# A change to a kernel

A Trainium2 kernel in raw Bass. Each change is traced through the code before it is run; then its result is given, and at the end why.

## The inputs

From the reference program:

~~~python
kernel_name = 'mk_recurrent_d2_jaxref_r8_50f9f7'
~~~

The reference program's inputs, by name, type and shape:

~~~text
L0_attn_x: float32 [8, 256, 256]
L0_attn_W_qkv: float32 [256, 768]
L0_attn_W_o: float32 [256, 256]
L0_ffn_W1: float32 [1024, 256]
L0_ffn_W2: float32 [256, 1024]
L0_ffn_W3: float32 [1024, 256]
L1_attn_wq: float32 [2048, 256]
L1_attn_wk: float32 [2048, 256]
L1_attn_wv: float32 [2048, 256]
L1_attn_wo: float32 [256, 2048]
L1_attn_q_norm_w: float32 [128]
L1_attn_k_norm_w: float32 [128]
L1_attn_rope_cos: float32 [256, 64]
L1_attn_rope_sin: float32 [256, 64]
L1_ffn_gate_w: float32 [16, 256]
L1_ffn_gate_b: float32 [16]
L1_ffn_w1_shared: float32 [256, 176]
L1_ffn_w2_shared: float32 [176, 256]
L1_ffn_w3_shared: float32 [256, 176]
L1_ffn_w1_routed: float32 [16, 256, 176]
L1_ffn_w2_routed: float32 [16, 176, 256]
L1_ffn_w3_routed: float32 [16, 256, 176]
~~~

## The kernel

This version passes the check below. Parts that the changes do not touch are left out, as marked.

~~~python
import concourse.bass as bass
from concourse import mybir
from contextlib import ExitStack
F32 = mybir.dt.float32
F32R = mybir.dt.float32r
BF16 = mybir.dt.bfloat16
ALU = mybir.AluOpType
ACT = mybir.ActivationFunctionType
AX = mybir.AxisListType
P = 128
NB, T, D = 8, 256, 256
TT, KD = T // P, D // P
NT = NB * TT
# ... lines 14 to 18 left out
FF = 1024
NJ = FF // P
H1, E1 = 16, 128
NU = H1 // 2
CAP = 50.0
NE, TOPK, HE = 16, 4, 176
NR = NE * HE // P
NC = NR + 2
NBLK, BLK = 4, 512
LN_EPS, RMS_EPS = 1e-5, 1e-6
def build(nc, x, pack_qk, pack_vo, pack_w1, pack_w3, pack_w2, pack_attn, pack_moe, gate_b, q_norm, k_norm,
          rope_cosT, rope_sinT, ident_c, hadamard_c, tri_add_c, tri_mul_c, alibi_q_c, alibi_k_c, head_mask_c, before_c, out):
    ctx = ExitStack()
    with ctx:
        def sem(name):
            return ctx.enter_context(nc.semaphore(name))
        def sb(name, shape, dt=F32, stack=ctx):
            return stack.enter_context(nc.sbuf_tensor(name, shape, dt))
        banks = [ctx.enter_context(nc.psum_tensor(f"bank{i}", [P, 512], F32)) for i in range(2)]
        trio = ctx.enter_context(nc.psum_tensor("trio", [P, 3, 512], F32))
        more = ctx.enter_context(nc.psum_tensor("more", [P, 3, 512], F32))
        xs_all = sb("x_all", [P, NT, D])
        probT = sb("probT", [P, NB * T], F32R)
        ident = sb("ident", [P, P])
        raw = sb("raw", [P, 2, 2048])
# ... lines 44 to 47 left out
        def sa(name, shape, dt=F32):
            return sb(name, shape, dt, a_stack)
        wqk_h, wqk_l = sa("wqk_h", [P, KD, NG * P], F32R), sa("wqk_l", [P, KD, NG * P], F32R)
        w1_h, w1_l = sa("w1_h", [P, KD, FF], F32R), sa("w1_l", [P, KD, FF], F32R)
        w3_h, w3_l = sa("w3_h", [P, KD, FF], F32R), sa("w3_l", [P, KD, FF], F32R)
        w2_h, w2_l = sa("w2_h", [P, NJ, D], F32R), sa("w2_l", [P, NJ, D], F32R)
        w2_a = sa("w2_a", [P, NJ * D])
# ... lines 55 to 58 left out
        st0, mv0, ve0, rs0 = sa("st0", [P, TT, 6]), sa("mv0", [P, TT, 2]), sa("ve0", [P, TT]), sa("rs0", [P, TT])
        xn0 = sa("xn0", [P, TT, D])
        xT0h, xT0l = sa("xT0h", [P, KD, T], F32R), sa("xT0l", [P, KD, T], F32R)
        qT0h, qT0l = sa("qT0h", [P, NG, T], F32R), sa("qT0l", [P, NG, T], F32R)
        kT0 = sa("kT0", [P, 2, T])
        kT0h, kT0l = sa("kT0h", [P, NG, T], F32R), sa("kT0l", [P, NG, T], F32R)
        kz0h, kz0l = sa("kz0h", [P, 2, GH, T], F32R), sa("kz0l", [P, 2, GH, T], F32R)
        v0 = sa("v0", [P, TT, H0, E0 + 1])
        nmax = sa("nmax", [P, NG, 2, GH])
        pex = sa("pex", [P, 3, GH, P])
        pT0 = sa("pT0", [P, 3, GH, P])
        rden0 = sa("rden0", [P, NG, TT, GH])
        y0 = sa("y0", [P, TT, D])
        th0, hid = sa("th0", [P, 2, T]), sa("hid", [P, 2, T])
        hid_h, hid_l = sa("hid_h", [P, 4, T], F32R), sa("hid_l", [P, 4, T], F32R)
        wvo_h, wvo_l = sa("wvo_h", [P, 1280], F32R), sa("wvo_l", [P, 1280], F32R)
        gate_bias, before = sa("gate_bias", [P, NE]), sa("before", [P, NE, NE])
        st1, mv1, ve1, rs1 = sa("st1", [P, TT, 6]), sa("mv1", [P, TT, 2]), sa("ve1", [P, TT]), sa("rs1", [P, TT])
        waited = sa("waited", [P, 1])
        xn1 = sa("xn1", [P, TT, D])
        yT0h, yT0l = sa("yT0h", [P, KD, T], F32R), sa("yT0l", [P, KD, T], F32R)
        s0 = sa("s0", [P, TT, D])
        gate0 = sa("gate0", [P, TT, D])
        xT1h_c, xT1l_c = sa("xT1h_c", [P, KD, T], F32R), sa("xT1l_c", [P, KD, T], F32R)
        lgT = sa("lgT", [P, T])
        r_th, r_sc = sa("r_th", [P, TT, NE]), sa("r_sc", [P, TT, NE])
        r_gt, r_ge = sa("r_gt", [P, TT, NE, NE]), sa("r_ge", [P, TT, NE, NE])
        r_rank, r_w = sa("r_rank", [P, TT, NE]), sa("r_w", [P, TT, NE])
        r_sum, r_p = sa("r_sum", [P, TT]), sa("r_p", [P, TT, NE])
        r_split = sa("r_split", [P, TT, P], F32R)
        a_stack.close()
        b_stack = ExitStack()
        def sbb(name, shape, dt=F32):
            return sb(name, shape, dt, b_stack)
# ... lines 93 to 98 stand in the diff
        qn = sbb("qn", [P, 2, TT, 2, E1])
        ssq, msq, rstd = sbb("ssq", [P, 2, TT, 4]), sbb("msq", [P, 2, 8]), sbb("rstd", [P, 2, 8])
        v1 = sbb("v1", [P, 4, TT, 2, E1 + 1])
        qT1, kT1 = sbb("qT1", [P, 2, 2, T]), sbb("kT1", [P, 2, 2, T])
        pT1 = sbb("pT1", [P, 2, 2, 3 * P])
        rden1 = sbb("rden1", [P, 2, TT, 2])
# ... lines 105 to 113 stand in the diff
        th_o, g_o = sb("th_o", [P, KD, BLK]), sb("g_o", [P, KD, BLK])
        xT1_dram = nc.dram_tensor("xT1_scratch", [2, NB, P, KD * T], F32).ap()
        x0_loaded, x_loaded, consts_loaded = sem("x0_loaded"), sem("x_loaded"), sem("consts_loaded")
        ident_loaded, w2_loaded = sem("ident_loaded"), sem("w2_loaded")
# ... lines 118 to 125 left out
        xT1_ps, lgT_ps, lg_ps, probT_ps = (sem(n) for n in ("xT1_ps", "lgT_ps", "lg_ps", "probT_ps"))
        xT0h_sb, v0_sb, exp0, pT0_sb, yT0h_sb, s0_sb, th0_sb, hidh_sb = (sem(n) for n in (
            "xT0h_sb", "v0_sb", "exp0", "pT0_sb", "yT0h_sb", "s0_sb", "th0_sb", "hidh_sb"))
        thf_sb, xT1h_sb, lgT_sb, rth_sb, probT_sb = (sem(n) for n in (
            "thf_sb", "xT1h_sb", "lgT_sb", "rth_sb", "probT_sb"))
        kT0_sb, kT0h_sb, kT0l_sb, qT0h_sb, qT0l_sb, kz0h_sb, kz0l_sb, alibi_hi, alibi_lo, xT1_stored = (sem(n) for n in (
# ... lines 132 to 137 left out
        rden0_sb, y0_sb, yT0l_sb, gf_sb, sgf_sb, x1_sb, route, split_sb = (sem(n) for n in (
            "rden0_sb", "y0_sb", "yT0l_sb", "gf_sb", "sgf_sb", "x1_sb", "route", "split_sb"))
        split_hi = sem("split_hi")
# ... lines 141 to 145 left out
        kT1_sb, rden1_sb, y1_sb, yT1l_sb, acc1, bw_lo, v1_ones = (sem(n) for n in (
            "kT1_sb", "rden1_sb", "y1_sb", "yT1l_sb", "acc1", "bw_lo", "v1_ones"))
        up1_ps, gate_ps, prob_ps, down1_ps, gT_ps = (sem(n) for n in ("up1_ps", "gate_ps", "prob_ps", "down1_ps", "gT_ps"))
        h3_sb, u_sb, th1_sb, wu_sb, z1_sb, z1h_sb, z1l_sb, acc_sb = (sem(n) for n in (
            "h3_sb", "u_sb", "th1_sb", "wu_sb", "z1_sb", "z1h_sb", "z1l_sb", "acc_sb"))
        cw_hi, cw_lo, rows_made, tho_sb, go_sb, so_sb, o_sb_made = (sem(n) for n in (
            "cw_hi", "cw_lo", "rows_made", "tho_sb", "go_sb", "so_sb", "o_sb_made"))
        N_CONST = 12
        def after(eng, s, value):
            if isinstance(value, int) and value <= 0:
                return
            eng.wait_ge(s, value)
        A_LOADS, C_PAIRS = 4, NC // 2
# ... lines 159 to 167 left out
        def _(sp):
            sp.dma_start(xs_all[:, 0:TT, :], x[0].rearrange("(t p) d -> p t d", p=P)).then_inc(x0_loaded, 16)
            sp.dma_start(ident[:], ident_c).then_inc(ident_loaded, 16)
            sp.dma_start(raw[:, 0, 0:KD * NG * P], pack_qk).then_inc(raw_loaded[0], 16)
            sp.dma_start(raw[:, 1, 0:1280], pack_vo).then_inc(raw_loaded[1], 16)
            for dst, src in ((head_mask, head_mask_c), (tri_add32, tri_add_c),
                             (hadamard, hadamard_c), (tri_mul, tri_mul_c), (before, before_c)):
# ... lines 175 to 177 left out
            sp.dma_start(gate_bias[:], gate_b.partition_broadcast(P)).then_inc(consts_loaded, 16)
            sp.dma_start(norm_w[:, 0:1], q_norm).then_inc(consts_loaded, 16)
# ... lines 180 to 194 stand in the diff
            sp.wait_ge(wa_hi, 4)
            sp.wait_ge(wa_lo, 4)
            sp.wait_ge(fw_lo, 1)
            for n in range(2):
                sp.dma_start(raw[:, (A_LOADS + n) % 2, :], pack_attn[n]).then_inc(raw_loaded[(A_LOADS + n) % 2], 16)
            def store_norm(b):
                sp.wait_ge(xT1l_sb, b + 1)
                for s, part in enumerate((xT1h_c, xT1l_c)):
                    sp.dma_start(xT1_dram[s, bass.ds(b, 1)].rearrange("a p n -> p (a n)"),
                                 part[:].bitcast(F32).rearrange("p k t -> p (k t)")).then_inc(xT1_stored, 16)
            def load_norm(b):
                sp.wait_ge(xT1_stored, 32 * (b + 1) if b == NB - 1 else 32 * (NB - 1))
# ... lines 207 to 216 left out
            with sp.Fori(0, NU // 2 - 1) as w:
                for n in range(2):
                    sp.wait_ge(bw_hi, 4 * (2 * w + n + 1))
                    sp.wait_ge(bw_lo, 4 * (2 * w + n + 1))
                    half = (A_LOADS + n) % 2
                    sp.dma_start(raw[:, half, :], pack_attn[bass.ds(2 * w + n + 2, 1)].rearrange("a p n -> p (a n)"))\
                      .then_inc(raw_loaded[half], 16)
            for n in range(2):
                sp.wait_ge(bw_hi, 4 * (NU - 1 + n))
                sp.wait_ge(bw_lo, 4 * (NU - 1 + n))
                half = (A_LOADS + NU + n) % 2
                sp.dma_start(raw[:, half, 0:1792], pack_moe[n]).then_inc(raw_loaded[half], 16)
            with sp.Fori(0, C_PAIRS // 2 - 1) as w:
                for n in range(2):
# ... lines 231 to 233 left out
                    half = (A_LOADS + NU + n) % 2
# ... lines 235 to 243 left out
        def _(pe):
# ... lines 245 to 321 left out
            def logits_T(b, n=0):
                pe.wait_ge(xT1l_sb, b + 1)
                gate = [w[:, 1024:1280].rearrange("p (k e) -> p k e", k=KD) for w in (wvo_h, wvo_l)]
# ... lines 325 to 333 left out
            def route_T(b, n=0):
                pe.wait_ge(split_sb, b + 1)
                for t in range(TT):
                    last = pe.transpose(banks[n][:, t * P:(t + 1) * P], r_split[:, t, :].bitcast(F32), ident[:])
                last.then_inc(probT_ps, 1)
# ... lines 339 to 356 left out
            def queries_keys(b, pair):
                o = banks[1][:, :].rearrange("p (g t) -> p g t", g=2)
                for n in range(2):
                    c = slice((2 * pair + n) * P, (2 * pair + n + 1) * P)
                    for k in range(KD):
                        last = three(o[:, n, :], wqk_h[:, k, c], wqk_l[:, k, c], xT0h[:, k, :], xT0l[:, k, :],
                                     k == 0, k == KD - 1)
                last.then_inc(qk0_ps, 1)
# ... lines 365 to 482 left out
            def project_qk(n, i, tt):
                b, par = i % NB, (i // NB) % 2
# ... lines 485 to 491 left out
            def project_v(n, i):
                b, par = i % NB, (i // NB) % 2
# ... lines 494 to 546 left out
            def project_o(n, i):
                par, r = (i // NB) % 2, i % 2
# ... lines 549 to 558 left out
            def unit_pair(w, first):
                for i in range(2 * NB):
# ... lines 561 to 568 left out
                    project_qk(n, i, 0)
                    after(pe, acc1, n - 3)
                    if first and i == 1:
# ... lines 572 to 579 stand in the diff
                        if not first or i >= 3:
                            pe.wait_ge(yT1l_sb, n - 2)
                        if first and i == 1:
# ... lines 583 to 597 left out
                    if not first or i >= 2:
                        pe.wait_ge(qT1_sb, n)
# ... lines 600 to 605 stand in the diff
            n = NU * NB
            pe.wait_ge(yT1l_sb, n - 2)
            transposes_qk(n - 1, -1)
            mix1(n - 2, -2)
            pe.wait_ge(acc1, n - 3)
# ... lines 611 to 614 left out
            pe.wait_ge(acc1, n - 2)
# ... lines 616 to 619 left out
            pe.wait_ge(acc1, n - 1)
# ... lines 621 to 623 left out
            bp = [trio[:, 2, :], more[:, 0, :]]
            bo = [more[:, 1, :], more[:, 2, :]]
            def hidden_up(m, i):
                par, blk, c, r = (i // 8) % 2, (i % 8) // 2, i % 2, i % 2
# ... lines 628 to 636 left out
            def spread_probs(m, i):
                par, blk, c, r = (i // 8) % 2, (i % 8) // 2, i % 2, i % 2
# ... lines 639 to 641 left out
            def hidden_down(m, i):
                par, c, r = (i // 8) % 2, i % 2, i % 2
# ... lines 644 to 651 left out
            def four_chunks(w, first, final):
                for i in range(16):
                    m = 16 * w + i
                    shared = final and i >= 8
                    if i % 8 == 0:
                        pe.wait_ge(cw_lo, 3 * (2 * w + i // 8 + 1))
                        if not shared:
                            pe.wait_ge(rows_made, 2 * w + i // 8 + 1)
                    hidden_up(m, i)
                    if not shared:
# ... lines 662 to 667 stand in the diff
                four_chunks(w, False, False)
            four_chunks(NC // 4 - 1, False, True)
# ... lines 670 to 687 stand in the diff
            act.activation(wqk_h[:].rearrange("p k c -> p (k c)"), raw[:, 0, 0:KD * NG * P], ACT.Copy).then_inc(wa_hi, 1)
            def norm_T0(b):
                act.wait_ge(xT0_ps, b + 1)
                act.activation(xT0h[:].rearrange("p k t -> p (k t)"), banks[0][:, :], ACT.Copy).then_inc(xT0h_sb, 1)
            def queries_keys(b, pair):
                act.wait_ge(qk0_ps, 2 * b + pair + 1)
                after(act, kT0l_sb, 2 * b + pair)
                act.activation(kT0[0:GR, :, :].rearrange("p g t -> p (g t)"), banks[1][GR:2 * GR, :], ACT.Copy)\
                   .then_inc(kT0_sb, 1)
                after(act, s0_ps, 4 * (b - 1) + 2 * pair + 2)
                act.activation(qT0h[0:GR, 2 * pair:2 * pair + 2, :].rearrange("p g t -> p (g t)"),
                               banks[1][0:GR, :], ACT.Copy).then_inc(qT0h_sb, 1)
                act.wait_ge(kT0_sb, 2 * b + pair + 1)
                act.activation(kT0h[0:GR, 2 * pair:2 * pair + 2, :], kT0[0:GR, :, :], ACT.Copy).then_inc(kT0h_sb, 1)
# ... lines 702 to 741 left out
            def logits_tanh(b):
                act.wait_ge(lg_ps, b + 1)
                o = banks[1][:, 0:TT * P].rearrange("p (t e) -> p t e", t=TT)
                act.activation(r_th[:], o[:, :, 0:NE], ACT.Tanh, scale=0.5).then_inc(rth_sb, 1)
            def route_T(b, n=0):
                act.wait_ge(probT_ps, b + 1)
                act.activation(probT[:, bass.ds(b * T, T)], banks[n][:, 0:T], ACT.Copy).then_inc(probT_sb, 1)
            def project_out(b):
                act.wait_ge(o0_ps, b + 1)
                after(act, x1_sb, b)
                act.activation(s0[:].rearrange("p t d -> p (t d)"), banks[0][:, :], ACT.Copy).then_inc(s0_sb, 1)
            def ffn_hi(n, w):
                raw_ready(act, n)
                act.activation(w[:].rearrange("p k c -> p (k c)"), raw[:, n % 2, :], ACT.Copy).then_inc(wa_hi, 1)
            def batch(b, first, final):
                t = b - 1
                if not first:
                    gate_out(t)
                queries_keys(b, 0)
# ... lines 761 to 774 stand in the diff
                               ACT.Copy).then_inc(v0_sb, 1)
                if first:
                    ffn_hi(3, w3_h)
# ... lines 778 to 789 left out
                if first:
                    act.wait_ge(fw_step, 6)
                    act.activation(w2_h[:].rearrange("p j d -> p (j d)"), raw[:, 1, :], ACT.Copy).then_inc(fw_hi, 1)
# ... lines 793 to 795 left out
                if first:
                    for i in range(4):
                        act.wait_ge(fw_done, i + 1)
                        act.activation(w2_h[:, 2 * i:2 * i + 2, :].rearrange("p j d -> p (j d)"), banks[i % 2][:, :],
                                       ACT.Copy, scale=0.5 * float(FF) ** -0.5).then_inc(w2_hi, 1)
# ... lines 801 to 827 left out
            act.activation(wvo_h[:], raw[:, 1, 0:1280], ACT.Copy).then_inc(wa_hi, 1)
# ... lines 829 to 834 left out
            def unit_hi(v, par, q):
                raw_half = (A_LOADS + par) % 2
                if q == 0:
                    act.wait_ge(raw_loaded[raw_half], (v - par) * 8 + 16 * ((A_LOADS + par) // 2 + 1))
                    after(act, o1_ps, NB * (v - 1))
                c = slice(512 * q, 512 * q + 512)
                act.activation(bw_h[:, par, c], raw[:, raw_half, c], ACT.Copy).then_inc(bw_hi, 1)
            def scores_exp(n, i):
                r = i % 2
                act.wait_ge(s1_ps, n + 1)
                act.wait_ge(rstd_sb, n + 1)
                for h in range(2):
                    act.activation(pT1[:, r, h, 0:T], trio[:, 0, h * T:(h + 1) * T], ACT.Tanh,
                                   scale=rstd[:, r, 2 + h:3 + h])
                    last = act.activation(pT1[:, r, h, T:T + P], trio[:, 1, h * P:(h + 1) * P], ACT.Tanh,
                                          scale=rstd[:, r, 6 + h:7 + h])
                last.then_inc(tanh1, 1)
            def step(n, i, first, last_unit, next_unit):
                def live(lag):
                    return not first or i >= lag
                for tt in range(TT):
                    act.wait_ge(qk1_ps, 2 * n + tt + 1)
                    if tt == 0:
# ... lines 858 to 864 stand in the diff
                    act.wait_ge(v1_ones, 1)
                act.activation(v1[:, i % 4, :, :, 0:E1], banks[0][:, :].rearrange("p (t h e) -> p t h e", t=TT, h=2),
# ... lines 867 to 869 left out
                if live(1):
                    key_query(n - 1, i - 1)
                    if first and i == 1:
                        logits_T(t, 1)
                    scores_exp(n - 1, i - 1)
                    if first and i == 1:
                        logits_tanh(t)
                if live(2):
                    out_hi(n - 2, i - 2)
                if live(1):
                    numerators(n - 1, i - 1)
                if not last_unit and 3 <= i % NB < 7:
                    unit_hi(next_unit, (i // NB + 1) % 2, i % NB - 3)
            def key_query(n, i):
                act.wait_ge(qT1_ps, n + 1)
                act.activation(qT1[:, i % 2, :, :].rearrange("p h t -> p (h t)"), trio[:, 2, :], ACT.Copy)\
                   .then_inc(qT1_sb, 1)
            def numerators(n, i):
                act.wait_ge(tanh1, n + 1)
                p = pT1[:, i % 2, :, :].rearrange("p h t -> p (h t)")
                act.activation(p, p, ACT.Exp, scale=CAP).then_inc(exp1, 1)
            def out_hi(n, i):
                act.wait_ge(yT1_ps, n + 1)
                after(act, o1_ps, n - 1)
                act.activation(yT1h[:, i % 2, :, :].rearrange("p h t -> p (h t)"), trio[:, 2, :], ACT.Copy)\
                   .then_inc(yT1h_sb, 1)
            def unit_pair(w, first, final):
                for i in range(2 * NB):
                    step(2 * NB * w + i, i, first, final and i >= NB, 2 * w + i // NB + 1)
            for q in range(4):
                unit_hi(0, 0, q)
            project_out(t)
            unit_pair(0, True, False)
# ... lines 903 to 914 stand in the diff
                    act.wait_ge(raw_loaded[raw_half], (p - par) * 8 + 16 * ((A_LOADS + NU + par) // 2 + 1))
                    after(act, down1_ps, 8 * (p - 1))
                c = slice(512 * q, 512 * q + 512)
                act.activation(cw_h[:, par, c], raw[:, raw_half, c], ACT.Copy).then_inc(cw_hi, 1)
# ... lines 919 to 924 stand in the diff
                after(act, z1_sb, m - 1)
                act.activation(h3[:, r, :], trio[:, r, :], ACT.Copy).then_inc(h3_sb, 1)
                if shared:
                    act.wait_ge(up1_ps, m + 1)
                    act.activation(th1[:, r, :], banks[r][:, :], ACT.Tanh, scale=0.5).then_inc(th1_sb, 1)
                else:
                    act.wait_ge(u_sb, m + 1)
                    act.activation(th1[:, r, :], u[:, r, :], ACT.Tanh, scale=0.5).then_inc(th1_sb, 1)
# ... lines 933 to 935 left out
            def four_chunks(w, final):
                for i in range(16):
                    expert_step(16 * w + i, i, final and i >= 8)
                    if 3 <= i % 8 < 6 and not (final and i >= 8):
                        p, par = 2 * w + i // 8 + 1, (i // 8 + 1) % 2
# ... lines 941 to 958 stand in the diff
                return xs_all[:, bass.ds(2 * b + t, 1), :].rearrange("p a d -> p (a d)")
            def seq(b):
                return xs_all[:, bass.ds(2 * b, TT), :]
            def f32(ap):
                return ap.bitcast(F32)
            def lo(out, full, hi):
                return dve.tensor_tensor(out=out, in0=full, in1=f32(hi), op=ALU.subtract)
            def stats(b, st, mv, ve, st_sem, mv_sem, ve_sem, x1_ready=None):
                if isinstance(b, int) and b == 0:
                    dve.wait_ge(x0_loaded, 16)
                else:
                    dve.wait_ge(x_loaded, 32)
                if x1_ready is not None:
                    dve.wait_ge(x1_sb, x1_ready)
                    dve.tensor_copy(waited[:], ident[:, 0:1])
# ... lines 974 to 984 left out
            def normalise(b, xn, mv, rs, rs_sem, xn_sem):
                dve.wait_ge(rs_sem, b + 1)
                for t in range(TT):
                    dve.tensor_scalar(out=xn[:, t, :], in0=tile(b, t), scalar1=mv[:, t, 0:1], scalar2=rs[:, t:t + 1],
                                      op0=ALU.subtract, op1=ALU.mult).then_inc(xn_sem, 1)
# ... lines 990 to 999 left out
            def keys_lo(b, pair):
                dve.wait_ge(kT0h_sb, 2 * b + pair + 1)
                c = slice(2 * pair, 2 * pair + 2)
                lo(kT0l[0:GR, c, :], kT0[0:GR, :, :], kT0h[0:GR, c, :]).then_inc(kT0l_sb, 1)
# ... lines 1004 to 1009 left out
            def queries_lo(b, pair):
                dve.wait_ge(qT0h_sb, 2 * b + pair + 1)
                lo(qT0l[0:GR, 2 * pair:2 * pair + 2, :].rearrange("p g t -> p (g t)"), banks[1][0:GR, :],
                   qT0h[0:GR, 2 * pair:2 * pair + 2, :].rearrange("p g t -> p (g t)")).then_inc(qT0l_sb, 1)
            def maxima(b, g):
                dve.wait_ge(s0_ps, 4 * b + g + 1)
                dve.tensor_reduce(out=nmax[:, g, 0, :], in_=trio[:, 0, :].rearrange("p (h k) -> p h k", h=GH),
                                  axis=AX.X, op=ALU.max, negate=True).then_inc(max0, 1)
                dve.tensor_reduce(out=nmax[:, g, 1, :], in_=trio[:, 1:3, :].rearrange("p c (h k) -> p h c k", h=GH),
                                  axis=AX.XY, op=ALU.max, negate=True).then_inc(max0, 1)
            def hidden(b, j):
# ... lines 1021 to 1023 left out
                dve.scalar_tensor_tensor(out=th0[:, r, :], in0=th0[:, r, :], scalar=1.0, in1=banks[n][:, 0:T],
                                         op0=ALU.add, op1=ALU.mult).then_inc(z0_sb, 1)
# ... lines 1026 to 1029 left out
            def heads_out(b, g):
# ... lines 1031 to 1033 left out
                dve.reciprocal(out=rden0[:, g, :, :], in_=o[:, :, :, E0]).then_inc(rden0_sb, 1)
# ... lines 1035 to 1039 left out
            def gate_out(b):
                dve.wait_ge(thf_sb, b + 1)
                flat = gate0[:].rearrange("p t d -> p (t d)")
                dve.scalar_tensor_tensor(out=flat, in0=flat, scalar=1.0, in1=more[:, 2, :], op0=ALU.add, op1=ALU.mult)\
                   .then_inc(gf_sb, 1)
            def gate_s(b):
                dve.wait_ge(gf_sb, b + 1)
                dve.wait_ge(s0_sb, b + 1)
                dve.tensor_tensor(out=gate0[:], in0=gate0[:], in1=s0[:], op=ALU.mult).then_inc(sgf_sb, 1)
            def residual(b):
                dve.wait_ge(sgf_sb, b + 1)
                dve.scalar_tensor_tensor(out=seq(b), in0=gate0[:], scalar=0.5, in1=seq(b), op0=ALU.mult, op1=ALU.add)\
                   .then_inc(x1_sb, 1)
            def norm_T1(b, n=0):
# ... lines 1054 to 1087 stand in the diff
                after(dve, fw_step, 2 * (k // 2))
                dve.wait_ge(wa_lo, 4)
                w2_b = xs_all[:, NT // 2:NT, :].rearrange("p t d -> p (t d)")
                places = [w2_a[:], w2_b, w2_a[:], raw[:, 1, :]]
                i, o = [v.rearrange("p (g two c) -> p g two c", two=2, c=s * D) for v in places[k // 2:k // 2 + 2]]
                dve.tensor_tensor(out=o[:, :, k % 2, :], in0=i[:, :, 0, :], in1=i[:, :, 1, :],
                                  op=(ALU.add, ALU.subtract)[k % 2]).then_inc(fw_step, 1)
            def hadamard_lo():
                dve.wait_ge(fw_hi, 1)
                lo(w2_l[:].rearrange("p j d -> p (j d)"), raw[:, 1, :], w2_h[:].rearrange("p j d -> p (j d)"))\
                    .then_inc(fw_lo, 1)
                for i in range(4):
                    dve.wait_ge(w2_hi, i + 1)
                    c = slice(2 * i, 2 * i + 2)
                    dve.scalar_tensor_tensor(out=w2_l[:, c, :].rearrange("p j d -> p (j d)"), in0=banks[i % 2][:, :],
                                             scalar=0.5 * float(FF) ** -0.5,
                                             in1=f32(w2_h[:, c, :]).rearrange("p j d -> p (j d)"),
                                             op0=ALU.mult, op1=ALU.subtract).then_inc(w2_lo, 1)
            def batch(b, first, final):
# ... lines 1107 to 1110 left out
                def ffn_lo(n, wl, wh):
                    dve.wait_ge(wa_hi, n + 1)
                    lo(wl[:].rearrange("p k c -> p (k c)"), raw[:, n % 2, :], wh[:].rearrange("p k c -> p (k c)"))\
                        .then_inc(wa_lo, 1)
                queries_lo(b, 0)
                keys_lo(b, 0)
                first_head_keys(b)
# ... lines 1118 to 1133 stand in the diff
                    gate_s(t)
                beside(0)
# ... lines 1136 to 1191 left out
            def unit_lo(v, par, q):
                half = (A_LOADS + par) % 2
# ... lines 1194 to 1196 left out
            def squares(n, i, tt):
# ... lines 1198 to 1201 left out
                dve.tensor_reduce(out=ssq[:, i % 2, tt, :], in_=sq[:, tt, :].rearrange("p (h e) -> p h e", h=4),
                                  axis=AX.X, op=ALU.add).then_inc(ssq_sb, 1)
# ... lines 1204 to 1207 left out
            def key_T(n, i, unit):
                dve.wait_ge(kT1_ps, n + 1)
                dve.tensor_tensor(out=kT1[:, i % 2, :, :], in0=more[:, 2, :].rearrange("p (h t) -> p h t", h=2),
                                  in1=qk_scale[:, bass.ds(2 * unit, 2)].unsqueeze(2).to_broadcast([P, 2, T]),
                                  op=ALU.mult).then_inc(kT1_sb, 1)
            def heads_out1(n, i):
                dve.wait_ge(y1_ps, n + 1)
                o = more[:, 0:2, 0:2 * (E1 + 1)].rearrange("p t (h e) -> p t h e", h=2)
                dve.reciprocal(out=rden1[:, i % 2, :, :], in_=o[:, :, :, E1]).then_inc(rden1_sb, 1)
# ... lines 1217 to 1220 left out
            def add_unit(n, i, first):
# ... lines 1222 to 1224 left out
                if first and 0 <= i < NB:
                    dve.tensor_copy(s, banks[1][:, :]).then_inc(acc1, 1)
                else:
                    after(dve, acc1, n + 1 - NB)
                    dve.tensor_tensor(out=s, in0=banks[1][:, :], in1=s, op=ALU.add).then_inc(acc1, 1)
            def out_lo(n, i):
                dve.wait_ge(yT1h_sb, n + 1)
                lo(yT1l[:, i % 2, :, :].rearrange("p h t -> p (h t)"), trio[:, 2, :],
                   yT1h[:, i % 2, :, :].rearrange("p h t -> p (h t)")).then_inc(yT1l_sb, 1)
            def unit_pair(w, first, final):
                for i in range(2 * NB):
# ... lines 1236 to 1238 left out
                    squares(n, i, 0)
                    squares(n, i, 1)
# ... lines 1241 to 1248 stand in the diff
                        heads_out1(n - 2, i - 2)
                    if live(3):
# ... lines 1251 to 1256 stand in the diff
            for q in range(4):
                unit_lo(0, 0, q)
# ... lines 1259 to 1262 left out
            dve.wait_ge(rope_made, 6)
            unit_pair(0, True, False)
# ... lines 1265 to 1288 stand in the diff
                    else:
                        dve.wait_ge(acc_sb, m - 7)
                        dve.tensor_tensor(out=a, in0=more[:, 1 + k, :], in1=a, op=ALU.add).then_inc(acc_sb, 1)
            def four_chunks(w, first, final):
                for i in range(16):
                    m, r = 16 * w + i, i % 2
                    shared = final and i >= 8
                    if shared:
                        dve.wait_ge(th1_sb, m + 1)
                        dve.scalar_tensor_tensor(out=u[:, r, :], in0=th1[:, r, :], scalar=1.0, in1=banks[r][:, :],
                                                 op0=ALU.add, op1=ALU.mult).then_inc(u_sb, 1)
                    else:
                        dve.wait_ge(up1_ps, m + 1)
                        dve.wait_ge(h3_sb, m + 1)
                        dve.tensor_tensor(out=u[:, r, :], in0=banks[r][:, :], in1=h3[:, r, :], op=ALU.mult)\
                           .then_inc(u_sb, 1)
                        dve.wait_ge(prob_ps, m + 1)
                        dve.wait_ge(u_sb, m + 1)
# ... lines 1307 to 1313 stand in the diff
                        dve.wait_ge(h3_sb, m + 1)
                        dve.tensor_tensor(out=z1[:, r, :], in0=u[:, r, :], in1=h3[:, r, :], op=ALU.mult)\
                           .then_inc(z1_sb, 1)
                    else:
                        dve.wait_ge(wu_sb, m + 1)
# ... lines 1319 to 1346 stand in the diff
            pool.memset(v0[:, :, :, E0:E0 + 1], 1.0).then_inc(pow_made, 1)
            pool.memset(r_split[:].bitcast(F32).rearrange("p t e -> p (t e)"), 0.0).then_inc(pow_made, 1)
# ... lines 1349 to 1354 left out
            def head_keys(b, g, parts, before):
                pool.wait_ge(kT0l_sb, 2 * b + g // 2 + 1)
                after(pool, s0_ps, 4 * b + g - 1)
                after(pool, hidl_sb, before)
# ... lines 1359 to 1444 left out
def _layouts(x, W_qkv, W_o, W1, W2, W3, wq, wk, wv, wo, gate_w, w1s, w2s, w3s, w1r, w2r, w3r):
# ... lines 1446 to 1450 left out
    gate = np.zeros((D, P), f)
# ... lines 1452 to 1460 left out
    for routed, shared in ((w1r, w1s), (w3r, w3s)):
# ... lines 1462 to 1476 left out
    return dict(pack_qk=qk, pack_vo=np.concatenate(vo, 1),
                pack_w1=chunks(np.ascontiguousarray(W1.T)).reshape(P, -1),
                pack_w3=chunks(np.ascontiguousarray(W3.T)).reshape(P, -1),
                pack_w2=chunks(np.ascontiguousarray(W2.T)).reshape(P, -1),
# ... lines 1481 to 1484 left out
def _constants():
# ... lines 1486 to 1499 left out
    before = np.broadcast_to((np.arange(NE)[None, :] < np.arange(NE)[:, None]), (P, NE, NE))
# ... lines 1501 to 1525 left out
~~~

## The check

Each version is built for the chip and then run in the instruction-level simulator with its race detector on. The run must end, and the outputs must be finite and agree with the reference within bounds. A version can fail by a data race, a semaphore race, a deadlock, NaN or inf, wrong values, a read of memory that it has not written, or a refusal by the build. The simulator fills memory that was never written with NaN and refuses most reads of bytes that still belong to an earlier tile.

## Change 1, to the kernel above

~~~diff
--- before.py
+++ after.py
@@ -93,6 +93,8 @@
         xT1h = sb("xT1h", [P, KD, NB * T], F32R)
         xT1l = sb("xT1l", [P, KD, NB * T], F32R)
         s_acc = sb("s_acc", [P, NT, D])
+        rows_cur = sb("rows_cur", [P, 2, 2, P], F32R)
+        cw_h, cw_l = sb("cw_h", [P, 2, 1536], F32R), sb("cw_l", [P, 2, 1536], F32R)
         bw_h, bw_l = sbb("bw_h", [P, 2, 2048], F32R), sbb("bw_l", [P, 2, 2048], F32R)
         xs = sbb("xs", [P, 2, TT, 2, 2, E1])
         sq = sbb("sq", [P, TT, 512])
@@ -105,9 +107,7 @@
         y1 = sbb("y1", [P, 2, TT, 2, E1])
         yT1h, yT1l = sbb("yT1h", [P, 2, 2, T], F32R), sbb("yT1l", [P, 2, 2, T], F32R)
         b_stack.close()
-        rows_cur = sb("rows_cur", [P, 2, 2, P], F32R)
         acc = sb("acc", [P, KD, NB * T])
-        cw_h, cw_l = sb("cw_h", [P, 2, 1536], F32R), sb("cw_l", [P, 2, 1536], F32R)
         h3, u, th1 = sb("h3", [P, 2, BLK]), sb("u", [P, 2, BLK]), sb("th1", [P, 2, BLK])
         w_u, z1 = sb("w_u", [P, 2, BLK]), sb("z1", [P, 2, BLK])
         z1h, z1l = sb("z1h", [P, 2, BLK], F32R), sb("z1l", [P, 2, BLK], F32R)
@@ -180,15 +180,15 @@
             sp.dma_start(norm_w[:, 1:2], k_norm).then_inc(consts_loaded, 16)
             sp.dma_start(cosT_sb[:], rope_cosT).then_inc(consts_loaded, 16)
             sp.dma_start(sinT_sb[:], rope_sinT).then_inc(consts_loaded, 16)
-            sp.dma_start(w2_a[:], pack_w2).then_inc(w2_loaded, 16)
-            sp.dma_start(xs_all[:, TT:NT // 2, :],
-                         x[1:NB // 2].rearrange("b (t p) d -> p (b t) d", p=P)).then_inc(x_loaded, 16)
             sp.wait_ge(wa_hi, 1)
             sp.wait_ge(wa_lo, 1)
             sp.dma_start(raw[:, 0, :], pack_w1).then_inc(raw_loaded[0], 16)
             sp.wait_ge(wa_hi, 2)
             sp.wait_ge(wa_lo, 2)
             sp.dma_start(raw[:, 1, :], pack_w3).then_inc(raw_loaded[1], 16)
+            sp.dma_start(w2_a[:], pack_w2).then_inc(w2_loaded, 16)
+            sp.dma_start(xs_all[:, TT:NT // 2, :],
+                         x[1:NB // 2].rearrange("b (t p) d -> p (b t) d", p=P)).then_inc(x_loaded, 16)
             sp.wait_ge(fw_step, 4)
             sp.dma_start(xs_all[:, NT // 2:NT, :],
                          x[NB // 2:NB].rearrange("b (t p) d -> p (b t) d", p=P)).then_inc(x_loaded, 16)
@@ -572,8 +572,7 @@
                         pe.wait_ge(xT1l_sb, NB)
                     if first and i == 2:
                         pe.wait_ge(rth_sb, NB)
-                    if first and i == 3:
-                        route_T(t, 1)
+                    if first and i == 5:
                         pe.wait_ge(probT_sb, NB)
                     project_qk(n, i, 1)
                     if not first or i >= 1:
@@ -600,6 +599,9 @@
                         transposes_y(n - 2, i - 2)
                     if first and i == 1:
                         logits(t)
+                    if first and i == 4:
+                        pe.wait_ge(acc1, 2)
+                        route_T(t, 1)
             unit_pair(0, True)
             with pe.Fori(1, NU // 2) as w:
                 unit_pair(w, False)
@@ -662,6 +664,21 @@
                         spread_probs(m, i)
                     if not first or i >= 2:
                         hidden_down(m - 2, i - 2)
+                    if final and i in (13, 15):
+                        gate_T((i - 13) // 2)
+            def gate_T(n):
+                pe.wait_ge(go_sb, n + 1)
+                for b in (2 * n, 2 * n + 1):
+                    if n == 0:
+                        pe.wait_ge(wu_sb, 8 * (C_PAIRS - 1))
+                    else:
+                        pe.wait_ge(so_sb, b - 1)
+                    o = bp[b % 2].rearrange("p (t d) -> p t d", t=TT)
+                    for t in range(TT):
+                        c = (b % 2) * T + t * P
+                        for k in range(KD):
+                            last = pe.transpose(o[:, t, k * P:(k + 1) * P], g_o[:, k, c:c + P], ident[:])
+                    last.then_inc(gT_ps, 1)
             pe.wait_ge(acc1, NU * NB)
             four_chunks(0, True, False)
             with pe.Fori(1, NC // 4 - 1) as w:
@@ -670,18 +687,8 @@
             m = 16 * (NC // 4)
             hidden_down(m - 2, -2)
             hidden_down(m - 1, -1)
-            for n in range(NB):
-                pe.wait_ge(go_sb, n // 2 + 1)
-                if n < 2:
-                    pe.wait_ge(u_sb, m)
-                else:
-                    pe.wait_ge(so_sb, n - 1)
-                o = banks[n % 2][:, :].rearrange("p (t d) -> p t d", t=TT)
-                for t in range(TT):
-                    c = (n % 2) * T + t * P
-                    for k in range(KD):
-                        last = pe.transpose(o[:, t, k * P:(k + 1) * P], g_o[:, k, c:c + P], ident[:])
-                last.then_inc(gT_ps, 1)
+            gate_T(2)
+            gate_T(3)
         @block.scalar
         def _(act):
             raw_ready(act, 0)
@@ -761,14 +768,14 @@
                 if not first:
                     project_out(t)
                 if first:
-                    ffn_hi(2, w1_h)
-                queries_keys(b, 1)
-                if first:
                     act.wait_ge(consts_loaded, 16 * N_CONST)
                     act.activation(qT0h[GR:KR, :, :].rearrange("p g t -> p (g t)"), alibi_q, ACT.Copy)\
                        .then_inc(alibi_hi, 1)
                     act.activation(kz0h[GR:KR, :, :, :].rearrange("p g h t -> p (g h t)"),
                                    alibi_k, ACT.Copy).then_inc(alibi_hi, 1)
+                queries_keys(b, 1)
+                if first:
+                    ffn_hi(2, w1_h)
                 act.wait_ge(v0_ps, b + 1)
                 after(act, y0_ps, 4 * b)
                 act.activation(v0[:, :, :, 0:E0], banks[0][:, :].rearrange("p (t h e) -> p t h e", t=TT, h=H0),
@@ -858,7 +865,7 @@
                         after(act, qT1_ps, n - 1)
                     act.activation(xs[:, i % 2, tt, :, :, :].rearrange("p s h e -> p (s h e)"), banks[tt][:, :],
                                    ACT.Copy).then_inc(xs_sb, 1)
-                    if first and i == 3 and tt == 0:
+                    if first and i == 5 and tt == 0:
                         route_T(t, 1)
                 act.wait_ge(v1_ps, n + 1)
                 if first and i == 0:
@@ -903,12 +910,6 @@
             with act.Fori(1, NU // 2 - 1) as w:
                 unit_pair(w, False, False)
             unit_pair(NU // 2 - 1, False, True)
-            n = NU * NB
-            key_query(n - 1, -1)
-            scores_exp(n - 1, -1)
-            out_hi(n - 2, -2)
-            numerators(n - 1, -1)
-            out_hi(n - 1, -1)
             def pair_hi(p, par, q):
                 raw_half = (A_LOADS + NU + par) % 2
                 if q == 0:
@@ -919,6 +920,15 @@
             def pair_rows(p, par):
                 act.activation(rows_cur[:, par, :, :].rearrange("p c h -> p (c h)"),
                                raw[:, (A_LOADS + NU + par) % 2, 1536:1536 + 2 * P], ACT.Copy).then_inc(rows_made, 1)
+            n = NU * NB
+            key_query(n - 1, -1)
+            scores_exp(n - 1, -1)
+            out_hi(n - 2, -2)
+            numerators(n - 1, -1)
+            for q in range(3):
+                pair_hi(0, 0, q)
+            pair_rows(0, 0)
+            out_hi(n - 1, -1)
             def expert_step(m, i, shared):
                 r = i % 2
                 act.wait_ge(gate_ps, m + 1)
@@ -941,18 +951,18 @@
                         pair_hi(p, par, i % 8 - 3)
                         if i % 8 == 3 and not final:
                             pair_rows(p, par)
+                    if final and i in (11, 13, 15):
+                        gate_tanh_out((i - 11) // 2)
+            def gate_tanh_out(n):
+                act.wait_ge(acc_sb, 8 * (C_PAIRS - 1) + 2 * n + 2)
+                after(act, go_sb, n)
+                act.activation(th_o[:], acc[:, :, n * BLK:(n + 1) * BLK], ACT.Tanh, scale=0.25).then_inc(tho_sb, 1)
             act.wait_ge(acc1, NU * NB)
-            for q in range(3):
-                pair_hi(0, 0, q)
-            pair_rows(0, 0)
             four_chunks(0, False)
             with act.Fori(1, NC // 4 - 1) as w:
                 four_chunks(w, False)
             four_chunks(NC // 4 - 1, True)
-            for n in range(NBLK):
-                act.wait_ge(acc_sb, 8 * (C_PAIRS - 1) + 2 * n + 2)
-                after(act, go_sb, n)
-                act.activation(th_o[:], acc[:, :, n * BLK:(n + 1) * BLK], ACT.Tanh, scale=0.25).then_inc(tho_sb, 1)
+            gate_tanh_out(3)
         @block.vector
         def _(dve):
             def tile(b, t):
@@ -1054,34 +1064,36 @@
                 dve.wait_ge(xT1h_sb, b + 1)
                 lo(xT1l_c[:].rearrange("p k t -> p (k t)"), banks[n][:, :], xT1h_c[:].rearrange("p k t -> p (k t)"))\
                     .then_inc(xT1l_sb, 1)
-            def router(b):
-                n = [0]
+            def router(b, parts=(0, 1)):
+                n = [5 * parts[0]]
                 def link(ins):
                     n[0] += 1
                     ins.then_inc(route, 1)
                     dve.wait_ge(route, 10 * b + n[0])
                 four = [P, TT, NE, NE]
-                dve.wait_ge(rth_sb, b + 1)
-                link(dve.scalar_tensor_tensor(out=r_sc[:], in0=r_th[:], scalar=0.5,
-                                              in1=gate_bias[:].unsqueeze(1).to_broadcast([P, TT, NE]),
-                                              op0=ALU.mult, op1=ALU.add))
-                other, own = r_sc[:].unsqueeze(2).to_broadcast(four), r_sc[:].unsqueeze(3).to_broadcast(four)
-                link(dve.tensor_tensor(out=r_ge[:], in0=other, in1=own, op=ALU.is_ge))
-                link(dve.tensor_tensor(out=r_ge[:], in0=r_ge[:], in1=before[:].unsqueeze(1).to_broadcast(four),
-                                       op=ALU.mult))
-                link(dve.tensor_tensor(out=r_gt[:], in0=other, in1=own, op=ALU.is_gt))
-                link(dve.tensor_tensor(out=r_gt[:], in0=r_gt[:], in1=r_ge[:], op=ALU.max))
-                link(dve.tensor_reduce(out=r_rank[:], in_=r_gt[:], axis=AX.X, op=ALU.add))
-                link(dve.scalar_tensor_tensor(out=r_w[:], in0=r_rank[:], scalar=float(TOPK), in1=r_sc[:],
-                                              op0=ALU.is_lt, op1=ALU.mult))
-                link(dve.tensor_reduce(out=r_sum[:], in_=r_w[:], axis=AX.X, op=ALU.add))
-                link(dve.reciprocal(out=r_sum[:], in_=r_sum[:]))
-                link(dve.tensor_tensor(out=r_p[:], in0=r_w[:], in1=r_sum[:].unsqueeze(2).to_broadcast([P, TT, NE]),
-                                       op=ALU.mult))
-                after(dve, probT_ps, b)
-                dve.tensor_copy(r_split[:, :, 0:NE], r_p[:]).then_inc(split_hi, 1)
-                dve.wait_ge(split_hi, b + 1)
-                lo(r_split[:, :, NE:2 * NE], r_p[:], r_split[:, :, 0:NE]).then_inc(split_sb, 1)
+                if 0 in parts:
+                    dve.wait_ge(rth_sb, b + 1)
+                    link(dve.scalar_tensor_tensor(out=r_sc[:], in0=r_th[:], scalar=0.5,
+                                                  in1=gate_bias[:].unsqueeze(1).to_broadcast([P, TT, NE]),
+                                                  op0=ALU.mult, op1=ALU.add))
+                    other, own = r_sc[:].unsqueeze(2).to_broadcast(four), r_sc[:].unsqueeze(3).to_broadcast(four)
+                    link(dve.tensor_tensor(out=r_ge[:], in0=other, in1=own, op=ALU.is_ge))
+                    link(dve.tensor_tensor(out=r_ge[:], in0=r_ge[:], in1=before[:].unsqueeze(1).to_broadcast(four),
+                                           op=ALU.mult))
+                    link(dve.tensor_tensor(out=r_gt[:], in0=other, in1=own, op=ALU.is_gt))
+                    link(dve.tensor_tensor(out=r_gt[:], in0=r_gt[:], in1=r_ge[:], op=ALU.max))
+                if 1 in parts:
+                    link(dve.tensor_reduce(out=r_rank[:], in_=r_gt[:], axis=AX.X, op=ALU.add))
+                    link(dve.scalar_tensor_tensor(out=r_w[:], in0=r_rank[:], scalar=float(TOPK), in1=r_sc[:],
+                                                  op0=ALU.is_lt, op1=ALU.mult))
+                    link(dve.tensor_reduce(out=r_sum[:], in_=r_w[:], axis=AX.X, op=ALU.add))
+                    link(dve.reciprocal(out=r_sum[:], in_=r_sum[:]))
+                    link(dve.tensor_tensor(out=r_p[:], in0=r_w[:], in1=r_sum[:].unsqueeze(2).to_broadcast([P, TT, NE]),
+                                           op=ALU.mult))
+                    after(dve, probT_ps, b)
+                    dve.tensor_copy(r_split[:, :, 0:NE], r_p[:]).then_inc(split_hi, 1)
+                    dve.wait_ge(split_hi, b + 1)
+                    lo(r_split[:, :, NE:2 * NE], r_p[:], r_split[:, :, 0:NE]).then_inc(split_sb, 1)
             def butterfly(k):
                 s = 1 << k // 2
                 dve.wait_ge(w2_loaded, 16)
@@ -1118,16 +1130,16 @@
                 if not first:
                     gate_out(t)
                 if first:
-                    ffn_lo(2, w1_l, w1_h)
-                queries_lo(b, 1)
-                keys_lo(b, 1)
-                if first:
                     dve.wait_ge(alibi_hi, 2)
                     lo(qT0l[GR:KR, :, :].rearrange("p g t -> p (g t)"), alibi_q,
                        qT0h[GR:KR, :, :].rearrange("p g t -> p (g t)")).then_inc(alibi_lo, 1)
                     lo(kz0l[GR:KR, :, :, :].rearrange("p g h t -> p (g h t)"),
                        alibi_k,
                        kz0h[GR:KR, :, :, :].rearrange("p g h t -> p (g h t)")).then_inc(alibi_lo, 1)
+                queries_lo(b, 1)
+                keys_lo(b, 1)
+                if first:
+                    ffn_lo(2, w1_l, w1_h)
                     ffn_lo(3, w3_l, w3_h)
                 maxima(b, 0)
                 if not first:
@@ -1241,8 +1253,6 @@
                     mean_squares(n, i)
                     if first and i == 0:
                         norm_T1(t, 1)
-                    if first and i == 2:
-                        router(t)
                     if live(1):
                         key_T(n - 1, i - 1, 2 * w + (i - 1) // NB)
                     if live(2):
@@ -1251,6 +1261,8 @@
                         add_unit(n - 3, i - 3, first)
                     if live(2):
                         out_lo(n - 2, i - 2)
+                    if first and i in (2, 3):
+                        router(t, (i - 2,))
                     if 3 <= i % NB < 7 and not (final and i >= NB):
                         unit_lo(2 * w + i // NB + 1, (i // NB + 1) % 2, i % NB - 3)
             dve.wait_ge(yT0_ps, NB)
@@ -1265,24 +1277,26 @@
             with dve.Fori(1, NU // 2 - 1) as w:
                 unit_pair(w, False, False)
             unit_pair(NU // 2 - 1, False, True)
+            def pair_lo(p, par, q):
+                half = (A_LOADS + NU + par) % 2
+                dve.wait_ge(cw_hi, 3 * p + q + 1)
+                c = slice(512 * q, 512 * q + 512)
+                lo(cw_l[:, par, c], raw[:, half, c], cw_h[:, par, c]).then_inc(cw_lo, 1)
             n = NU * NB
             key_T(n - 1, -1, NU - 1)
             heads_out1(n - 2, -2)
             add_unit(n - 3, -3, False)
             out_lo(n - 2, -2)
             add_unit(n - 2, -2, False)
+            for q in range(3):
+                pair_lo(0, 0, q)
             heads_out1(n - 1, -1)
             out_lo(n - 1, -1)
             add_unit(n - 1, -1, False)
-            def pair_lo(p, par, q):
-                half = (A_LOADS + NU + par) % 2
-                dve.wait_ge(cw_hi, 3 * p + q + 1)
-                c = slice(512 * q, 512 * q + 512)
-                lo(cw_l[:, par, c], raw[:, half, c], cw_h[:, par, c]).then_inc(cw_lo, 1)
-            def add_pair(m, i, first):
+            def add_pair(m, i, first, halves=range(KD)):
                 blk = (i % 8) // 2
                 dve.wait_ge(down1_ps, m + 1)
-                for k in range(KD):
+                for k in halves:
                     a = acc[:, k, blk * BLK:(blk + 1) * BLK]
                     if first and 0 <= i < 8:
                         dve.tensor_copy(a, more[:, 1 + k, :]).then_inc(acc_sb, 1)
@@ -1307,7 +1321,7 @@
                         prob = trio[:, 2, :] if r == 0 else more[:, 0, :]
                         dve.tensor_tensor(out=w_u[:, r, :], in0=prob, in1=u[:, r, :], op=ALU.mult).then_inc(wu_sb, 1)
                     if i % 2 == 1 and (not first or i >= 3):
-                        add_pair(m - 2, i - 2, first)
+                        add_pair(m - 2, i - 2, first, (0,))
                     after(dve, z1l_sb, m - 1)
                     if shared:
                         dve.wait_ge(u_sb, m + 1)
@@ -1319,28 +1333,39 @@
                         dve.wait_ge(th1_sb, m + 1)
                         dve.scalar_tensor_tensor(out=z1[:, r, :], in0=th1[:, r, :], scalar=1.0, in1=w_u[:, r, :],
                                                  op0=ALU.add, op1=ALU.mult).then_inc(z1_sb, 1)
-                    if 3 <= i % 8 < 6 and not shared:
-                        pair_lo(2 * w + i // 8 + 1, (i // 8 + 1) % 2, i % 8 - 3)
-            for q in range(3):
-                pair_lo(0, 0, q)
+                    if i % 2 == 1 and (not first or i >= 3):
+                        add_pair(m - 2, i - 2, first, (1,))
+                    if 4 <= i % 8 < 7 and not shared:
+                        pair_lo(2 * w + i // 8 + 1, (i // 8 + 1) % 2, i % 8 - 4)
+                    if final and i in (12, 14):
+                        gate_out1((i - 12) // 2)
+                    if final and i == 14:
+                        block_out(0)
+            def gate_out1(n):
+                dve.wait_ge(tho_sb, n + 1)
+                after(dve, gT_ps, 2 * n)
+                dve.scalar_tensor_tensor(out=g_o[:], in0=th_o[:], scalar=1.0, in1=acc[:, :, n * BLK:(n + 1) * BLK],
+                                         op0=ALU.add, op1=ALU.mult).then_inc(go_sb, 1)
+            def block_out(n):
+                for b in (2 * n, 2 * n + 1):
+                    dve.wait_ge(gT_ps, b + 1)
+                    gate = trio[:, 2, :] if b % 2 == 0 else more[:, 0, :]
+                    s = s_acc[:, 2 * b:2 * b + 2, :].rearrange("p t d -> p (t d)")
+                    dve.tensor_tensor(out=s, in0=gate, in1=s, op=ALU.mult).then_inc(so_sb, 1)
+                    dve.wait_ge(so_sb, b + 1)
+                    xb = xs_all[:, 2 * b:2 * b + 2, :].rearrange("p t d -> p (t d)")
+                    dve.scalar_tensor_tensor(out=xb, in0=s, scalar=0.25, in1=xb, op0=ALU.mult, op1=ALU.add)\
+                       .then_inc(o_sb_made, 1)
             four_chunks(0, True, False)
             with dve.Fori(1, NC // 4 - 1) as w:
                 four_chunks(w, False, False)
             four_chunks(NC // 4 - 1, False, True)
+            gate_out1(2)
+            block_out(1)
             add_pair(16 * (NC // 4) - 1, -1, False)
-            for n in range(NBLK):
-                dve.wait_ge(tho_sb, n + 1)
-                after(dve, gT_ps, 2 * n)
-                dve.scalar_tensor_tensor(out=g_o[:], in0=th_o[:], scalar=1.0, in1=acc[:, :, n * BLK:(n + 1) * BLK],
-                                         op0=ALU.add, op1=ALU.mult).then_inc(go_sb, 1)
-                for b in (2 * n, 2 * n + 1):
-                    dve.wait_ge(gT_ps, b + 1)
-                    s = s_acc[:, 2 * b:2 * b + 2, :].rearrange("p t d -> p (t d)")
-                    dve.tensor_tensor(out=s, in0=banks[b % 2][:, :], in1=s, op=ALU.mult).then_inc(so_sb, 1)
-                    dve.wait_ge(so_sb, b + 1)
-                    xb = xs_all[:, 2 * b:2 * b + 2, :].rearrange("p t d -> p (t d)")
-                    dve.scalar_tensor_tensor(out=xb, in0=s, scalar=0.25, in1=xb, op0=ALU.mult, op1=ALU.add)\
-                       .then_inc(o_sb_made, 1)
+            gate_out1(3)
+            block_out(2)
+            block_out(3)
         @block.gpsimd
         def _(pool):
             pool.memset(half_pow[:], -0.5).then_inc(pow_made, 1)
~~~

### Trace

1. Hunks in order.
   - Allocation: `rows_cur`, `cw_h`, `cw_l` move from after `b_stack.close()` to before `bw_h`, so every `sbb` buffer shifts up.
   - SP: the `w2_a` and `xs_all` loads go after the w1/w3 loads.
   - PE: `route_T` goes from i==3 to the end of i==4 behind `acc1 >= 2`; `probT_sb` is awaited at i==5. `gate_T` replaces the tail loop and uses `bp` instead of `banks`.
   - ACT: `ffn_hi(2)` goes later; `route_T` at i==5; `pair_hi(0)` into the unit tail; `gate_tanh_out` at i 11, 13, 15.
   - DVE: `router` splits into two parts, run at the end of i==2 and i==3; `pair_lo` one step later; `add_pair` by halves; `gate_out1` and `block_out`.

2. Space. Bytes per partition.
   - Persistent, printed: `xs_all` 16384, `probT` 8192, `ident` 512, `raw` 16384, total 41472. Lines 44 to 47 are unseen; call them G.
   - Common: xT1h/xT1l 32768, s_acc 16384, moved buffers 2048 + 24576, total 75776.
   - The b set: bw 32768, xs 8192, sq 4096, qn 4096, statistics 192, v1 8256, qT1/kT1 8192, pT1 6144, rden1 32, y1 4096, yT1h/l 8192, total 84256.
   - Sum 201504 + G. The a set sums to about 168180 plus unseen lines 55 to 58 (H), so phase A already needs about 209650 + G + H. The new sum is smaller, so it fits wherever phase A fitted.
   - The Trainium skill gives about 208 KiB (212992) usable, which bounds G + H to roughly 3340.

3. What do the shifted b buffers now lie on? Offsets are from the start of the a region.
   - Shapes used: `v0` is filled from 512 columns `(t h e)`, so H0*E0 = 256, with H0 = E0 = 16. `maxima` gives GH = 4, and `4 * b + g` gives NG = 4.
   - Phase A: w2_a ends at 65536. Then, plus H: qT0h ends about 75856, qT0l 79952, kT0 82000, kT0l 90192, kz0l 106576, v0 108752, pT0 121168, y0 123344, hid_l 135632, wvo_h 140752, wvo_l 145872, `gate_bias` 145872–145936, `before` 145936–146960, xn1 to about 149090, xT1h_c about 157284–159332, xT1l_c to 161380, then lgT and the r_* buffers.
   - b before the change: starts at 49152, ends at 133408, below wvo_h. Nothing in phase B touched wvo, gate_bias or before.
   - b after: starts at 75776. bw_h 75776–92160, bw_l to 108544, xs to 116736, sq to 120832, qn to 124928, v1 to 133376, qT1 to 137472, kT1 to 141568, pT1 141568–147712, y1 147744–151840, yT1h to 155936, yT1l to 160032.

4. Early overlaps. bw_h half 0 (75776–83968) lies on qT0h, qT0l and kT0. ACT writes it in `unit_hi(0, 0, q)` after batch 7, whose exponentials needed the scores; the operands are consumed by then. xs lies on pex/pT0 and is written after `project_out(t)`, whose `act.wait_ge(o0_ps, b + 1)` follows the products. v1 lies on hid/hid_h/hid_l; the wait of the Pool memset for `v1_ones` is in left-out lines, so that place stays undecided.

5. Do logits still read good gate weights? `logits_T` reads wvo columns 1024:1280 at i==1: wvo_h 139728+H on, wvo_l 144848+H on. kT1 slot 0 ends at 139520 and pT1 slot 0 at 144640, so step 1 writes miss both. Slot 1 is written at step 2 from PE results issued after the logits. Those reads survive.

6. Do `gate_bias` and `before` survive until the router? The new line `if first and i in (2, 3): router(t, (i - 2,))` reads both at the end of DVE step 2. pT1 slot 1 is 144640–147712. ACT step 2 runs `scores_exp(1, 1)`, whose tanh fills slot 1 completely, then `out_hi(0, 0)`, then `numerators(1, 1)`, which rewrites slot 1 in place with Exp.
   - DVE step 2 runs `key_T(1)`, heads_out1(0), `out_lo(0)`, then the router. `out_lo` waits `yT1h_sb >= 1`, which ACT raises in `out_hi(0)`, after the tanh writes. The tanh has therefore replaced the bytes before the router reads, for H under about 1770.
   - `numerators(1)` waits only on `tanh1`. No router semaphore is awaited by ACT there, and the router's `rth_sb` came from step 1. The Exp write and the DVE reads are unordered: a data race.
   - The old place of the router, before `key_T(n - 1, ...)`, would have held the scores back; that order is gone.

7. Does a larger H escape? `before` then sits at 145936+H, inside y1 slot 0 (147744–149792) for H from 784 to 3856. y1 slot 0 belongs to the head output of unit 0, whose writing lines are left out, produced ahead of yT1 and so ahead of `out_lo(0)`. The mask would then be overwritten in order and the values wrong. The two ranges together cover every H that step 2 allows, assuming stack placement as the `ExitStack` closes indicate.

8. A second clash: yT1l slot 1 (157984–160032) lies on xT1h_c/xT1l_c for H under about 2750. `store_norm(7)` reads those by DMA from SP. DVE writes yT1l slot 1 in `out_lo(1)` at i==3, waiting only `yT1h_sb >= 2`. `xT1_stored` is awaited by SP in `load_norm`; no printed DVE or ACT wait names it before that write. The Trainium skill makes the completion semaphore the only sign that a DMA has finished. Another possible race.

9. Remaining hunks. `route_T` on banks[1] at i==4 waits `acc1 >= 2`; ACT copies it at i==5, and PE waits `probT_sb` before `project_qk(n, i, 1)`: ordered. With C_PAIRS = 12, `gate_tanh_out(0)` at i==11 waits acc_sb 90 = 88 + 2, met by the halves of DVE i==11. `gate_out1(0)` at i==12 lets PE run `gate_T(0)` at i==13, and `block_out(0)` at i==14 follows: no cycle. The `bp` banks are free in shared steps, since the last multiply is covered by `wu_sb >= 88`. `cw_lo` for the next pair is finished at i%8==6, ahead of its use at 0.

10. `w2_a` and x loads: `butterfly` waits `w2_loaded`, `stats` waits `x_loaded`; the w1/w3 gates need only the first two lo/hi pairs. No stall found.

11. Weighing: the shift of 26624 bytes puts phase B buffers on constants and staging that phase A's last batch still uses. The first clash is pT1's Exp, or the y1 write, against the router's reads, with the xT1 store against yT1l beside it. The expected report is a data race; if only y1 overlapped, it would be wrong values.

Verdict before the run: it fails with a data race (chance of passing: 12 in 100).

### Result

The version read memory that it had not written, or went out of bounds.

~~~text
RuntimeError: Attempt to read data for sbuf tensor gate_bias (id: 55) accessed memory that's potentially conflicting with
  - y1 (line 36, 
~~~

## Trying a fix

Step 7 found it: `gate_bias` (id 55) is the table the router reads, `y1` the shifted buffer on it; the message is cut after "line 36". The repair needs cast buffers clear of an unshifted phase B, which also closes steps 6 and 8.

~~~diff
--- before.py
+++ after.py
@@ -94,6 +94,4 @@
         xT1l = sb("xT1l", [P, KD, NB * T], F32R)
         s_acc = sb("s_acc", [P, NT, D])
-        rows_cur = sb("rows_cur", [P, 2, 2, P], F32R)
-        cw_h, cw_l = sb("cw_h", [P, 2, 1536], F32R), sb("cw_l", [P, 2, 1536], F32R)
         bw_h, bw_l = sbb("bw_h", [P, 2, 2048], F32R), sbb("bw_l", [P, 2, 2048], F32R)
         xs = sbb("xs", [P, 2, TT, 2, 2, E1])
@@ -113,4 +111,7 @@
         z1h, z1l = sb("z1h", [P, 2, BLK], F32R), sb("z1l", [P, 2, BLK], F32R)
         th_o, g_o = sb("th_o", [P, KD, BLK]), sb("g_o", [P, KD, BLK])
+        sb("gap", [P, 8192])
+        rows_cur = sb("rows_cur", [P, 2, 2, P], F32R)
+        cw_h, cw_l = sb("cw_h", [P, 2, 1536], F32R), sb("cw_l", [P, 2, 1536], F32R)
         xT1_dram = nc.dram_tensor("xT1_scratch", [2, NB, P, KD * T], F32).ap()
         x0_loaded, x_loaded, consts_loaded = sem("x0_loaded"), sem("x_loaded"), sem("consts_loaded")
~~~

Phase B regains offsets 49152 to 133408, below `gate_bias`. The buffers from `acc` to `g_o` take 53248 bytes and `gap` 32768, so the cast buffers start at 135168, past `yT1l`, and end at 161792. That makes 203264 + G, under phase A's need. Early casts touch no live unit buffer. The remaining risk is a hazard in the later hunks, the unit tail or the final gate, that the stopped run never reached; it weighs less than the cured overlap. Chance of passing: 84 in 100.

The patched version passed the check.

The run bears out the overlap: with phase B back at 49152 to 133408 the router's reads pass, and the later hunks, not tested alone, pass with them. The patch cures the fault by placement, with no added wait; it was not run on a chip. It gives up 32768 bytes to `gap`, of which 31008 would do. Placing `gate_bias` and `before` outside the reused region would mend the read but leave step 8's overlap.

## Why change 1 failed

The check refuses most reads of bytes that another buffer has taken over, this one among them, as the message shows; it did not pass these bytes on as values. Before the change two things protected the router: the unit buffers ended at 133408, below its tables, and it ran before `heads_out1`. The change removed both. The lines that write `y1` are left out; that the write comes with `heads_out1` is inferred from that function's place and its wait on `y1_ps`. A chip would be harmed (not run), since attention output lies where the router reads its bias and mask.

The trace in hindsight. Step 7 had `y1` over `before` but did not place `gate_bias`, the table that the message names, which meets `y1` only for H above 1808; so "Step 7 found it" above holds for the clash with `y1` and not for the table. Step 7 also closed on "The mask would then be overwritten in order and the values wrong", which assumed that the read would go through. Step 6 made the same omission: it states "The tanh has therefore replaced the bytes before the router reads", a certain stale read for small H, yet step 11 left it out, put the Exp race first and expected a data race. With H above 1808, `before` starts past pT1's end at 147712, and `gate_bias` would touch pT1 only for H under 1840, so step 6's race is likely absent here.

Step 5 left H out of one comparison: "step 1 writes miss both" holds only for H up to 816. With H above 1808, columns 1024:1280 of `wvo_h`, at 139728+H to 140752+H, reach into pT1 slot 0 (141568–144640), which `scores_exp` fills at step 1. What likely protects those reads is order: ACT's `logits_T(t, 1)` stands before `scores_exp(n - 1, i - 1)`, though its wait is in left-out lines.

Step 8's second clash was sound as a possible race for H under about 2750; the failing version stopped at the router in step 2, before the write at step 3, so no run shows whether it fires. In the patched version `yT1l` ends at 133408, below the staging buffers, and the overlap is gone. Step 4's undecided place, `v1` on the hidden-layer buffers, goes back to its earlier offsets in the same way.

To carry over. When an allocation moves ahead of a region that two phases reuse, compare each shifted buffer with every buffer of the earlier phase that may still be read, constants and DMA staging among them, and check their last reads against the first new write. This check refuses most reads that an overwrite by another buffer is ordered before, so such an overwrite should rank above a possible race.
